# A change to a kernel

A Trainium2 kernel in raw Bass for eight cores. Each change is traced through the code before it is run; then its result is given, and at the end why.

## The inputs

The reference program's inputs, by name, type and shape, before any split over the cores:

~~~text
x: float32 [8, 112, 512]
ctx_2048: float32 [8, 375, 512]
mask_Bx1xSxS2_ff0: float32 [8, 1, 112, 375]
L0_xattn_ln1_scale: float32 [512]
L0_xattn_ln1_offset: float32 [512]
L0_xattn_wq1: float32 [512, 2048]
L0_xattn_bq1: float32 [2048]
L0_xattn_wk1: float32 [512, 2048]
L0_xattn_bk1: float32 [2048]
L0_xattn_wv1: float32 [512, 2048]
L0_xattn_bv1: float32 [2048]
L0_xattn_wo1: float32 [2048, 512]
L0_xattn_bo1: float32 [512]
L0_xattn_bias_k1: float32 [1, 1, 16, 128]
L0_xattn_bias_v1: float32 [1, 1, 16, 128]
L0_xattn_ln2_scale: float32 [512]
L0_xattn_ln2_offset: float32 [512]
L0_xattn_wq2: float32 [512, 2048]
L0_xattn_bq2: float32 [2048]
L0_xattn_wk2: float32 [512, 2048]
L0_xattn_bk2: float32 [2048]
L0_xattn_wv2: float32 [512, 2048]
L0_xattn_bv2: float32 [2048]
L0_xattn_wo2: float32 [2048, 512]
L0_xattn_bo2: float32 [512]
L0_xattn_bias_k2: float32 [1, 1, 16, 128]
L0_xattn_bias_v2: float32 [1, 1, 16, 128]
L0_xattn_ln_mlp_scale: float32 [512]
L0_xattn_ln_mlp_offset: float32 [512]
L0_xattn_w_fc1: float32 [512, 2048]
L0_xattn_b_fc1: float32 [2048]
L0_xattn_w_fc2: float32 [2048, 512]
L0_xattn_b_fc2: float32 [512]
L1_xattn_Wq: float32 [512, 512]
L1_xattn_bq: float32 [512]
L1_xattn_Wk: float32 [512, 128]
L1_xattn_bk: float32 [128]
L1_xattn_Wv: float32 [512, 128]
L1_xattn_bv: float32 [128]
L1_xattn_Wo: float32 [512, 512]
L1_xattn_bo: float32 [512]
L1_xattn_gamma: float32 [512]
L1_xattn_beta: float32 [512]
~~~

## The kernel

This version passes the check below. Parts that the changes do not touch are left out, as marked.

~~~python
from contextlib import ExitStack
import numpy as np
import concourse.bass as bass
from concourse import mybir
from concourse.alu_op_type import AluOpType as ALU
F32 = mybir.dt.float32
F32R = mybir.dt.float32r
ACT = mybir.ActivationFunctionType
AX = mybir.AxisListType
CORES = 8
P = 128
S, D = 112, 512
T = 375
T1 = T + 1
C = D // P
LAYERS = 2
H, HD = 16, 128
HG = 4
G = H // HG
GROUPS = LAYERS * G
TILES = [(0, 128), (128, 128), (256, T1 - 256)]
NT = len(TILES)
F = 2048
MG = F // D
# ... lines 25 to 31 stand in the diff
SCALE1 = float(HS) ** -0.5
EPS0, EPS1 = 1e-5, 1e-6
LN_STEPS = 6
PASSES = ((0, 0), (0, 1), (1, 0))
RAW = 3
KT = 6
PR = 4
PS = 3
TB = 4
P_BK, P_BV, P_BIASK = (i * LAYERS * H for i in range(3))
P_NORM = 3 * LAYERS * H
P_FC1 = P_NORM + 3 * 2 * C
P_BK1 = P_FC1 + F // P
P_BV1 = P_BK1 + PAIRS
P_LOW1 = P_BV1 + 1
P_BLOW1 = P_LOW1 + 1
P_ALL = P_BLOW1 + PAIRS
BODY_BLOCKS = [
# ... lines 50 to 58 left out
FIRST_BLOCKS = [("K", 0), ("V", 0), ("Q", 0), ("K", 1)]
LAST_BLOCKS = [("A", 2), ("A", 3), ("B", 0), ("B", 1), ("B", 2), ("B", 3), ("LQ", 0), ("LO", 0)]
BLOCKS = FIRST_BLOCKS + sum(BODY_BLOCKS, []) + LAST_BLOCKS
BLOCK = {name: b for b, name in enumerate(BLOCKS)}
SLOT = {"K": 0, "Q": 1, "O": 2, "V": 3}
LAST_SLOT = {("K1", 0): 0, ("A", 0): 1, ("A", 1): 3, ("A", 2): 2, ("A", 3): 0, ("B", 0): 1, ("B", 1): 3, ("B", 2): 2, ("B", 3): 0,
             ("LQ", 0): 1, ("LO", 0): 3}
# ... lines 66 to 87 stand in the diff
    return "w_lo", 4 * DVE_BLOCKS.index(name) + chunk + 1
def slot_of(name):
    return LAST_SLOT.get(name, SLOT.get(name[0]))
def projections():
    order = [("V", 0, i) for i in range(NT)] + [("Q", 0, 0)]
    for w in range(GROUPS):
        n = w + 1
        keys = [("K", n, h) for h in range(HG)]
        if w % G:
            order += [("V", w, i) for i in range(NT)]
        if w == GROUPS - 1:
            order += [("K1", 0, c) for c in range(PAIRS)]
        elif w % G == 0:
            order += keys[:3] + [("Q", n, 0)] + keys[3:]
        elif w % G == G - 1:
# ... lines 103 to 106 left out
NUMBER = {name: n for n, name in enumerate(projections())}
# ... lines 108 to 124 left out
def build(nc, x_d, first_d, mask_d, w_d, wv_d, par_d, pick_d, rows_d, qrow_d, vrow_d, gb_d, out_d):
    st = ExitStack()
    with st:
        def sb(name, shape, dt=F32):
            return st.enter_context(nc.sbuf_tensor(name, shape, dt))
        def sem(name):
            return st.enter_context(nc.semaphore(name))
        def f32(ap):
            return ap.bitcast(F32)
        def after(eng, s, count):
            if count > 0:
                eng.wait_ge(s, count)
        bank = [st.enter_context(nc.psum_tensor(f"bank{i}", [P, 512], F32)) for i in range(8)]
        proj, s_ps, t_ps, o_ps, y_ps = bank[0:3], bank[3:5], bank[5], bank[6], bank[7]
        x_sb = sb("x_sb", [S, D])
        hn = sb("hn", [S, D])
        hT = sb("hT", [P, C, S])
# ... lines 142 to 150 left out
        par = sb("par", [P, P_ALL])
        p_all = sb("p_all", [P, PS * J * PW])
        pT_s = sb("pT_s", [P, 2, 2, NT * S], F32R)
        qT_s = sb("qT_s", [P, 2, HG, S], F32R)
        q_sb = sb("q_sb", [S, D])
        q_row = sb("q_row", [S, D])
        wide = sb("wide", [P, HG, S])
        oT_s = sb("oT_s", [P, 2, HG, S], F32R)
        bo = sb("bo", [S, 4, D])
        gb = bo[:, 0:2, :]
        ident = sb("ident", [P, P])
        pick = sb("pick", [P, PICK], F32R)
        wv_s = sb("wv_s", [P, 2, C * P], F32R)
        v_wide = sb("v_wide", [P, NT, KV, 2 * HS])
        mask_sb = sb("mask_sb", [S, T])
# ... lines 166 to 174 left out
        zsum1 = sb("zsum1", [S, J, KV])
        p_sb = p_all[0:S, :].rearrange("p (s t) -> p s t", s=PS * J)
        first = p_all[:, 0:C * (T + D)].rearrange("p (c n) -> p c n", c=C)
        vbias_in = p_all[0:GROUPS, C * (T + D):C * (T + D) + 2 * D].rearrange("p (k n) -> p k n", k=2)
        wv_raw = p_all[:, PR * PW:PR * PW + C * P]
        pick_raw = p_all[:, PR * PW + C * P:PR * PW + C * P + PICK]
        kT_flat = kT_s[:, :, :, :].rearrange("p s l t -> p (s l t)")
        kh_all = kT_flat[:, 0:KV * T1].rearrange("p (c a t) -> p c a t", c=PAIRS, a=2)
        k1_high = kT_flat[:, KV * T1:(KV + 2) * T1].rearrange("p (s t) -> p s t", s=2)
        qh_all = v_s[:, :, :, :].rearrange("p l i n -> p (l i n)")[:, 0:PAIRS * J * S].rearrange(
            "p (c j q) -> p c j q", c=PAIRS, j=J)
        g_s = v_s[:, :, :, :].rearrange("p l i n -> p (l i n)")[:, 0:4 * HG * S].rearrange(
            "p (s l f q) -> p s l f q", s=2, l=2, f=HG)
        f_sb = ctx_raw[0:S, 0:2 * D].rearrange("p (s n) -> p s n", s=2)
        g32 = [wide, hT]
# ... lines 190 to 198 stand in the diff
        pv_ps = (o_ps, y_ps)
# ... lines 200 to 209 stand in the diff
        k0_mm, k0_out = sem("k0_mm"), sem("k0_out")
        w_loaded = [sem(f"w_loaded{i}") for i in range(RAW)]
        vbias_loaded, wv_loaded, pick_loaded, mask_loaded, gb_loaded = (
            sem(n) for n in ("vbias_loaded", "wv_loaded", "pick_loaded", "mask_loaded", "gb_loaded"))
        v_row = sem("v_row")
        v1_mm, v1_out = sem("v1_mm"), sem("v1_out")
        proj_mm, qt_mm, s_mm, t_mm, pv_mm, y_mm, ht_mm, gt_mm, fc2_mm, pick_mm, s1_mm, t1_mm, pv1_mm, z_mm = (
            sem(n) for n in ("proj_mm", "qt_mm", "s_mm", "t_mm", "pv_mm", "y_mm", "ht_mm", "gt_mm", "fc2_mm", "pick_mm",
                             "s1_mm", "t1_mm", "pv1_mm", "z_mm"))
        (w_hi, ctx_hi, k_hi, v_hi, exp_done, pt_hi, o_hi, q_hi, ht_act, hb_hi, wv_hi, pick_out, k1_hi, gelu_done,
         o_part, qh_act, exp1, pt1_act, z_out) = (
# ... lines 221 to 232 stand in the diff
            eng.wait_ge(by_name[s], count)
        def weight_parts(name, chunk):
# ... lines 235 to 243 stand in the diff
            if w:
                eng.wait_ge(proj_mm, NUMBER["K", w, h] + 1)
            else:
                eng.wait_ge(k0_mm, h + 1)
        def weights(name, lo):
            return w_split[:, slot_of(name), lo, :].rearrange("p (c n) -> p c n", c=4)
        block = st.enter_context(nc.Block())
        @block.sync
        def _(sp):
            for i, cs in enumerate((slice(0, 1), slice(1, 2), slice(2, 4))):
                sp.dma_start(first[:, cs, :], first_d[:, cs, :]).then_inc(first_loaded[i], 16)
            sp.dma_start(par[:, :], par_d).then_inc(par_loaded, 16)
            sp.dma_start(x_sb[:, :], x_d).then_inc(x_loaded, 16)
            def load_query_row(w):
                if w:
                    sp.wait_ge(proj_out, NUMBER["Q", w - 1, 0] + 1)
                sp.dma_start(q_row[:, :], qrow_d[w:w + 1, :].partition_broadcast(S)).then_inc(q_row_loaded, 16)
            def load(b):
# ... lines 262 to 264 left out
                if b > RAW:
                    wait_low(sp, BLOCKS[b - RAW])
                sp.dma_start(w_raw[:, b % RAW, :], w_d[b - 1]).then_inc(w_loaded[b % RAW], 16)
# ... lines 268 to 270 left out
            sp.dma_start(vbias_in, vrow_d).then_inc(vbias_loaded, 16)
            load(3)
            sp.dma_start(bo[:, :, :], rows_d.partition_broadcast(S)).then_inc(rows_loaded, 16)
            for b in range(RAW + 1, RAW + 4):
                load(b)
            sp.wait_ge(ctx_lo, C)
            wait_low(sp, ("K", 0))
            sp.dma_start(wv_raw, wv_d).then_inc(wv_loaded, 16)
            sp.dma_start(pick_raw, pick_d).then_inc(pick_loaded, 16)
            sp.dma_start(mask_sb[:, :], mask_d).then_inc(mask_loaded, 16)
            for b in range(RAW + 4, len(BLOCKS)):
# ... lines 282 to 291 stand in the diff
            pool.memset(ident[:, :], 0.0).then_inc(pool_step, 1)
            pool.memset(f32(ctx_s[:, :, :, 0:1]), 0.0).then_inc(consts, 1)
            pool.memset(rstd[:, 3:4], -0.5).then_inc(consts, 1)
            pool.wait_ge(pool_step, 1)
            pool.affine_select(out=ident[:, :], in_=ident[:, :], compare_op=ALU.not_equal, fill=1.0, base=0,
                               pattern=[[-1, P]], channel_multiplier=1).then_inc(consts, 1)
            pool.wait_ge(par_loaded, 16)
            bias_k = par[:, P_BIASK:P_BIASK + LAYERS * H]
            pool.tensor_copy(kbias_s[:, 0, :], bias_k).then_inc(kbias, 1)
            pool.wait_ge(kbias, 1)
            pool.tensor_tensor(kbias_s[:, 1, :], bias_k, f32(kbias_s[:, 0, :]), ALU.subtract).then_inc(kbias, 1)
            pool.wait_ge(kbias, 2)
            def key_columns(w):
                for h in range(HG):
                    n = HG * w + h
                    after(pool, s_mm, n - KT + 1)
                    pool.tensor_copy(kT_s[:, n % KT, :, 0:1], f32(kbias_s[:, :, n:n + 1])).then_inc(k_col, 1)
# ... lines 309 to 365 left out
            pool.wait_ge(t_mm, HG * GROUPS)
            pool.memset(p_sb[:, 0:PR, T:T1], 0.0).then_inc(pads, 1)
            pool.memset(f32(kh_all[:, :, :, 0:1]), 0.0).then_inc(pads, 1)
            for a in range(2):
                other = slice((1 - a) * 4 * HS, (2 - a) * 4 * HS)
                pool.wait_ge(pads, 5 + a)
                pool.memset(f32(kh_all[other, :, a, 1:T1]), 0.0).then_inc(pads, 1)
            pool.wait_ge(pads, 7)
            pool.wait_ge(g_lo, MG)
            split(("LQ", 0))
            add_bias_row(3)
            b = BLOCK["LO", 0]
            pool.wait_ge(w_loaded[b % RAW], loads(b))
            for c in range(4):
                hi, _, full = weight_parts(("LO", 0), c)
                pool.tensor_copy(hi, full).then_inc(last_hi, 1)
            for c in range(4):
# ... lines 383 to 388 stand in the diff
            def split(b, c):
                name = BLOCKS[b]
                if b and c == 0:
                    act.wait_ge(w_loaded[b % RAW], loads(b))
                    if release(name):
                        s, count = release(name)
                        act.wait_ge(by_name[s], count)
                hi, _, full = weight_parts(name, c)
                act.activation(hi, full, ACT.Copy).then_inc(w_hi, 1)
            def key_hi(w, h):
                n = HG * w + h
                wait_keys(act, w, h)
                after(act, s_mm, n - KT + 1)
                act.activation(kT_s[:, n % KT, 0, 1:T1], keys_out(w, h)[:, 1:T1], ACT.Identity,
                               bias=par[:, P_BK + n:P_BK + n + 1]).then_inc(k_hi, 1)
            def value_hi(w, i):
                rows = TILES[i][1]
# ... lines 406 to 408 left out
            def exps(w, h):
# ... lines 410 to 414 left out
                act.activation(p_sb[:, n % PR, 0:T1], s_ps[n % 2][0:S, 0:T1], ACT.Exp, bias=nmax[:, n % PR:n % PR + 1],
                               accum_out=zsum[:, n % PR:n % PR + 1]).then_inc(exp_done, 1)
# ... lines 417 to 436 left out
            def input_hi(times):
                act.wait_ge(ht_mm, times + 1)
                at = P_NORM + times * 2 * C
                for c in range(2):
                    act.activation(hT[:, c, :], t_ps[:, c * S:(c + 1) * S], ACT.Identity, scale=par[:, at + c:at + c + 1],
                                   bias=par[:, at + C + c:at + C + c + 1]).then_inc(ht_act, 1)
# ... lines 443 to 546 left out
            def keys1_hi(c):
# ... lines 548 to 553 left out
                act.activation(k1_high[:, c % 2, 1:T1], proj[n % 3][:, 1:T1], ACT.Identity, scale=par[:, P_LOW1:P_LOW1 + 1],
                               bias=par[:, P_BLOW1 + c:P_BLOW1 + c + 1]).then_inc(k1_hi, 1)
# ... lines 556 to 558 left out
            def gelus(m):
                act.wait_ge(gt_mm, m + 1)
                after(act, g_lo, m - 1)
                for f in range(HG):
                    act.activation(g32[m % 2][:, f, :], (t_ps, o_ps)[m % 2][:, f * S:(f + 1) * S], ACT.Gelu,
                                   bias=par[:, P_FC1 + HG * m + f:P_FC1 + HG * m + f + 1]).then_inc(gelu_done, 1)
# ... lines 565 to 621 left out
            gelus(2)
            split_all(("B", 3))
            gelus(3)
            load_table(1, ACT.Exp)
            split_all(("LQ", 0))
            for half in range(2):
# ... lines 628 to 674 stand in the diff
            def product(out, pairs, part=None, weight=None):
                for i in part or range(len(pairs)):
                    l, r = pairs[i]
                    if weight:
                        wait_low(pe, weight, i)
                    for k, (a, b) in enumerate(PASSES):
                        mm = pe.matmul(out, l(a), r(b), start=(i == 0 and k == 0),
                                       stop=(i == len(pairs) - 1 and k == len(PASSES) - 1))
                return mm
            def projection(name, rows, cols, pairs, part=None, weight=None):
                n = NUMBER[name]
                if part is None or 0 in part:
                    assert n == done[0]
                    after(pe, proj_out, n - 2)
                mm = product(proj[n % 3][0:rows, 0:cols], pairs, part, weight)
                if part is None or len(pairs) - 1 in part:
                    mm.then_inc(proj_mm, 1)
# ... lines 692 to 696 left out
            def values(w, i, part=None):
                first, rows = TILES[i]
# ... lines 699 to 733 left out
            def head_out(w, h):
# ... lines 735 to 742 left out
                out, first = pv_ps[h // 2], h % 2 * 2 * S
# ... lines 744 to 850 left out
            def values1(t, part=range(C)):
                rows = P if t < NT - 1 else T - (NT - 1) * P
                if t == 0 and 0 in part:
                    pe.wait_ge(wv_lo, 1)
                    pe.wait_ge(exp_done, HG * GROUPS)
                mm = product(v1_ps[t][0:rows, :], [
                    (lambda l, c=c: ctx_s[:, l, c, 1 + t * P:1 + t * P + rows],
                     lambda l, c=c: wv_s[:, l, c * P:(c + 1) * P]) for c in range(C)], part)
                if C - 1 in part:
                    mm.then_inc(v1_mm, 1)
# ... lines 861 to 868 left out
            def fc2_part(m, f, half):
                cols = slice(half * D // 2, (half + 1) * D // 2)
# ... lines 871 to 937 left out
            values1(0)
# ... lines 939 to 946 left out
            fc1_turn(3)
            fc2(1)
            fc2(2)
            fc2(3)
            def turn_x(half):
                pe.wait_ge(y_add, GROUPS + half + 1)
# ... lines 953 to 961 stand in the diff
                        if c % 2 == 0:
                            pe.wait_ge(hb_lo, 2 * (LAYERS + 1) + c // 2 + 1)
                        wait_low(pe, ("LQ", 0), c)
# ... lines 965 to 1091 stand in the diff
                dve.wait_ge(s_hi, count)
                dve.tensor_tensor(out_lo, full, f32(out_hi), ALU.subtract).then_inc(s_lo, 1)
            def split(b, c):
                if BLOCKS[b] in DVE_BLOCKS:
                    hi, lo, full = weight_parts(BLOCKS[b], c)
                    low(hi, lo, full, w_hi, 4 * b + c + 1, w_lo)
            def key_lo(w, h):
                n = HG * w + h
                dve.wait_ge(k_hi, n + 1)
                dve.scalar_tensor_tensor(kT_s[:, n % KT, 1, 1:T1], keys_out(w, h)[:, 1:T1],
                                         par[:, P_BK + n:P_BK + n + 1], f32(kT_s[:, n % KT, 0, 1:T1]),
                                         ALU.add, ALU.subtract).then_inc(proj_out if w else k0_out, 1)
            def value_lo(w, i):
                rows = TILES[i][1]
                low(v_s[0:rows, 0, i, :], v_s[0:rows, 1, i, :], proj[NUMBER["V", w, i] % 3][0:rows, :], v_hi, NT * w + i + 1, proj_out)
# ... lines 1107 to 1120 left out
            def heads_add(w, pair):
                dve.wait_ge(o_part, 2 * w + pair + 1)
                for h in range(2 * pair, 2 * pair + 2):
                    first, bias = h % 2 * 2 * S, P_BV + HG * w + h
# ... lines 1125 to 1293 left out
            def keys1_lo(c):
                n = NUMBER["K1", 0, c]
                dve.wait_ge(k1_hi, c + 1)
                for a in range(2):
                    rows = slice(4 * a * HS, 4 * (a + 1) * HS)
# ... lines 1299 to 1301 left out
            def values1_out(t):
# ... lines 1303 to 1305 left out
                rows = P if t < NT - 1 else T - (NT - 1) * P
# ... lines 1307 to 1395 left out
            for half in range(2):
                cols = slice(half * D // 2, (half + 1) * D // 2)
                dve.wait_ge(fc2_mm, MG + half)
                if half == 0:
                    dve.wait_ge(bo_add, 3)
                    dve.wait_ge(y_add, GROUPS)
                dve.tensor_tensor(x_sb[:, cols], x_sb[:, cols], f2_ps[half][0:S, 0:D // 2], ALU.add).then_inc(y_add, 1)
            for half in range(2):
                cs = slice(2 * half, 2 * half + 2)
                low(hb_s[:, 0, cs, :], hb_s[:, 1, cs, :], (t_ps, y_ps)[half][:, 0:2 * S].rearrange("p (c q) -> p c q", c=2),
# ... lines 1406 to 1482 stand in the diff
            dve.bn_aggr(mv[:, :], stats_halves[:, :, :]).then_inc(ln_step, 2)
            dve.wait_ge(ln_step, base + 2)
            dve.tensor_scalar(rstd[:, 0:1], mv[:, 1:2], EPS1, None, ALU.add).then_inc(ln_step, 1)
            dve.wait_ge(gb_loaded, 16)
            dve.scalar_tensor_tensor(x_sb[:, :], x_sb[:, :], mv[:, 0:1], gb[:, 0, :], ALU.subtract, ALU.mult).then_inc(fin, 1)
            inverse_deviation(3)
            dve.wait_ge(fin, 1)
            for half in range(2):
                cols = slice(half * D // 2, (half + 1) * D // 2)
                dve.scalar_tensor_tensor(x_sb[:, cols], x_sb[:, cols], rstd[:, 1:2], gb[:, 1, cols], ALU.mult, ALU.add).then_inc(fin, 1)
def lay_out(a):
    f = {k: np.asarray(v) for k, v in a.items()}
    def w_in(w):
        return w.reshape(C, P, -1).transpose(1, 0, 2).reshape(P, -1)
    L = lambda name, i: f[f"L0_xattn_{name}{i + 1}"]
# ... lines 1498 to 1515 left out
    par = [col(L(n, i)) for n in ("bk", "bv", "bias_k") for i in range(LAYERS)]
# ... lines 1517 to 1520 left out
    for a in range(2):
        rows = slice((4 * a + 2) * HS, 4 * (a + 1) * HS)
# ... lines 1523 to 1525 left out
    pick = np.zeros((PAIRS, 2, HS, PICK), np.float32)
# ... lines 1527 to 1557 left out
~~~

## The check

Each version is built for the chip and then run in the instruction-level simulator with its race detector on. The run must end, and the outputs must be finite and agree with the reference within bounds. A version can fail by a data race, a semaphore race, a deadlock, NaN or inf, wrong values, a read of memory that it has not written, or a refusal by the build. The simulator fills memory that was never written with NaN and refuses most reads of bytes that still belong to an earlier tile.

## Change 1, to the kernel above

~~~diff
--- before.py
+++ after.py
@@ -25,7 +25,8 @@
 KV, HS = 8, 16
 J = 4
 PAIRS = KV // 2
-ORDER = [2 * p + a for a in range(2) for p in range(PAIRS)]
+UNITS = [(jp, a, cp) for jp in range(2) for a in range(2) for cp in range(2)]
+LAST = len(UNITS) - 1
 PICK = HS + PAIRS * P
 PW = NT * P
 SCALE0 = float(HD) ** -0.5
@@ -66,22 +67,18 @@
 POOL_BLOCKS = [name for name in BLOCKS if name in (("Q", 0), ("A", 1), ("A", 2), ("LQ", 0), ("LO", 0)) or name[0] == "O"
                or name[0] == "Q" and name[1] % G]
 DVE_BLOCKS = [name for name in BLOCKS if name not in POOL_BLOCKS]
-PT_TILES = 16
+PT_TILES = 12
 PT_EARLY = 14
 RAW_FREE = 4 * D
+HEADS1 = (slice(0, 2), slice(2, 3), slice(3, 4))
 assert BLOCK["LO", 0] % RAW == 0
-WHOLE = 2
-PICKED = [(0, 0), (1, 0), (0, 1), (1, 1), (2, WHOLE), (3, WHOLE)]
-QH_ACT = [(0, 0), (1, 1), (3, WHOLE)]
-QH_DVE = [(1, 0), (0, 1), (2, WHOLE)]
-PICK_COLS = [slice(0, 2), slice(2, 4), slice(0, 4)]
-PT_ACT = [(k, t) for k in range(KV) for t in range(NT) if t == 0 or t == 2 and k % 4 == 3]
-PT_DVE = [(k, t) for k in range(KV) for t in range(NT) if (k, t) not in PT_ACT]
-def pt_tile(k, t):
-    n = NT * k + t
-    return n if n < PT_TILES else (n - PT_TILES) % J * NT + (n - PT_TILES) // J
-def pt_free(k, t):
-    return max(0, (NT * k + t - PT_TILES) // J + 1)
+PICKED = [(c, jp) for jp in range(2) for c in range(PAIRS)]
+QH_ACT = [(c, jp) for c, jp in PICKED if c % 2 == 0]
+QH_DVE = [(c, jp) for c, jp in PICKED if c % 2]
+PT_ACT = [(u, t) for u in range(len(UNITS)) for t in range(NT) if t == 0 or t == 2 and u % 4 == 3]
+PT_DVE = [(u, t) for u in range(len(UNITS)) for t in range(NT) if (u, t) not in PT_ACT]
+def pt_free(u, t):
+    return NT * ((u - PT_TILES // NT) // 2) + t + 1
 def low_count(name, chunk):
     if name in POOL_BLOCKS:
         return "w_lo_pool", 4 * POOL_BLOCKS.index(name) + chunk + 1
@@ -190,9 +187,6 @@
         raw_flat = w_raw[:, :, :].rearrange("p s n -> p (s n)")
         pT1 = [raw_flat[:, RAW_FREE + i * J * S:RAW_FREE + (i + 1) * J * S] for i in range(PT_EARLY - NT - 2)] + [
             ctx_raw[:, i * J * S:(i + 1) * J * S] for i in range(NT)]
-        for i, home in ((2, hT), (5, wide)):
-            pT1.insert(i, home[:, :, :].rearrange("p j q -> p (j q)"))
-        pT1 += [raw_flat[:, i * J * S:(i + 1) * J * S] for i in range(PT_TILES - PT_EARLY)]
         z_sb = hT
         rz_wide = q_sb[:, :].rearrange("s (j k d) -> s j k d", j=J, k=KV)
         k0_ps = (s_ps[0], s_ps[1], o_ps, y_ps)
@@ -200,10 +194,11 @@
         f2_ps = (y_ps, s_ps[0])
         q1_ps = (t_ps, y_ps)
         q1_out = (proj[NUMBER["Q1", 0, 0] % 3], proj[(NUMBER["Q1", 0, 0] + 1) % 3])
+        z1_ps = (t_ps, s_ps[0])
         y1_ps = (y_ps, s_ps[1])
         v1_ps = (s_ps[1][:, 0:P], o_ps[:, 0:P], o_ps[:, P:2 * P])
         s1_ps = (s_ps[0], s_ps[1], y_ps)
-        t1_ps = (proj[0], proj[1], proj[2], t_ps)
+        pick_ps = (proj[0], proj[1], proj[2], t_ps)
         x_loaded, par_loaded, out_stored, rows_loaded, q_row_loaded = (
             sem(n) for n in ("x_loaded", "par_loaded", "out_stored", "rows_loaded", "q_row_loaded"))
         first_loaded = [sem(f"first_loaded{i}") for i in range(3)]
@@ -221,12 +216,12 @@
             sem(n) for n in ("w_hi", "ctx_hi", "k_hi", "v_hi", "exp_done", "pt_hi", "o_hi", "q_hi", "ht_act", "hb_hi",
                              "wv_hi", "pick_out", "k1_hi", "gelu_done", "o_part", "qh_act", "exp1", "pt1_act", "z_out"))
         (w_lo, ctx_lo, proj_out, max_done, z_inv, p_norm, pt_lo, o_add, o_lo, q_lo, y_add, ln_step, hn_out, ht_dve,
-         hb_lo, wv_lo, g_hi, g_lo, max1_done, pt1_dve, z1_inv, z_wide, o_norm, fin, k1_lo, qh_dve, half_stats) = (
+         hb_lo, wv_lo, g_hi, g_lo, max1_done, pt1_dve, z1_inv, o_norm, fin, k1_lo, qh_dve, half_stats) = (
             sem(n) for n in ("w_lo", "ctx_lo", "proj_out", "max_done", "z_inv", "p_norm", "pt_lo", "o_add", "o_lo",                              "q_lo", "y_add", "ln_step", "hn_out", "ht_dve", "hb_lo", "wv_lo", "g_hi", "g_lo", "max1_done",
-                             "pt1_dve", "z1_inv", "z_wide", "o_norm", "fin",
+                             "pt1_dve", "z1_inv", "o_norm", "fin",
                              "k1_lo", "qh_dve", "half_stats"))
-        consts, pool_step, kbias, k_col, root, bo_add, pads, w_lo_pool, last_hi = (
-            sem(n) for n in ("consts", "pool_step", "kbias", "k_col", "root", "bo_add", "pads", "w_lo_pool", "last_hi"))
+        consts, pool_step, kbias, k_col, root, bo_add, pads, w_lo_pool, last_hi, z_wide = (
+            sem(n) for n in ("consts", "pool_step", "kbias", "k_col", "root", "bo_add", "pads", "w_lo_pool", "last_hi", "z_wide"))
         by_name = {"k0_mm": k0_mm, "proj_mm": proj_mm, "y_mm": y_mm, "fc2_mm": fc2_mm, "w_lo": w_lo, "w_lo_pool": w_lo_pool}
         def wait_low(eng, name, chunk=3):
             s, count = low_count(name, chunk)
@@ -235,9 +230,17 @@
             b, cols = BLOCK[name], slice(chunk * D, (chunk + 1) * D)
             full = w_raw[:, b % RAW, cols] if b else first[:, chunk, T:T + D]
             return w_split[:, slot_of(name), 0, cols], w_split[:, slot_of(name), 1, cols], full
-        def pick_out_ps(c, part):
-            n, cols = PICKED.index((c, part)) % TB, PICK_COLS[part]
-            return t1_ps[n][:, 0:(cols.stop - cols.start) * S].rearrange("p (j q) -> p j q", q=S)
+        def pick_out_ps(c, jp):
+            return pick_ps[PICKED.index((c, jp)) % TB][:, 0:2 * S].rearrange("p (j q) -> p j q", q=S)
+        def wait_probs(eng, u, t):
+            if (u, t) in PT_ACT:
+                eng.wait_ge(pt1_act, PT_ACT.index((u, t)) + 1)
+            else:
+                eng.wait_ge(pt1_dve, PT_DVE.index((u, t)) + 1)
+        def unit_item(u, i):
+            jp, a, cp = UNITS[u]
+            c, j = 2 * cp + i // 2, 2 * jp + i % 2
+            return c, a, j, u % PS * J + i
         def keys_out(w, h):
             return proj[NUMBER["K", w, h] % 3] if w else k0_ps[h]
         def wait_keys(eng, w, h):
@@ -282,10 +285,8 @@
                 load(b)
             sp.wait_ge(bo_add, 2)
             sp.dma_start(gb, gb_d.partition_broadcast(S)).then_inc(gb_loaded, 16)
-            for half in range(2):
-                cols = slice(half * D // 2, (half + 1) * D // 2)
-                sp.wait_ge(fin, half + 2)
-                sp.dma_start(out_d[:, cols], x_sb[:, cols]).then_inc(out_stored, 16)
+            sp.wait_ge(fin, 2)
+            sp.dma_start(out_d[:, 0:D // 2], x_sb[:, 0:D // 2]).then_inc(out_stored, 16)
             sp.wait_ge(out_stored, 32)
         @block.gpsimd
         def _(pool):
@@ -383,6 +384,10 @@
                 hi, lo, full = weight_parts(("LO", 0), c)
                 pool.wait_ge(last_hi, c + 1)
                 pool.tensor_tensor(lo, full, f32(hi), ALU.subtract).then_inc(w_lo_pool, 1)
+            for jp in range(2):
+                js = slice(2 * jp, 2 * jp + 2)
+                pool.wait_ge(z1_inv, jp + 1)
+                pool.tensor_copy(rz_wide[:, js, :, :], zsum1[:, js, :].unsqueeze(3).broadcast_to([S, 2, KV, HS])).then_inc(z_wide, 1)
             inverse_root(3)
         @block.scalar
         def _(act):
@@ -628,47 +633,62 @@
                 act.wait_ge(ht_mm, 4 + half)
                 act.activation(hb_s[:, 0, 2 * half:2 * half + 2, :], q1_ps[half][:, 0:2 * S].rearrange("p (c q) -> p c q", c=2),
                                ACT.Copy).then_inc(hb_hi, 1)
-            for half in range(2):
+            def queries1_hi(half):
                 act.wait_ge(qt_mm, GROUPS + half + 1)
                 act.activation(qT_s[:, 0, 2 * half:2 * half + 2, :], q1_ps[half][:, 0:2 * S].rearrange("p (j q) -> p j q", j=2),
                                ACT.Copy, scale=SCALE1).then_inc(q_hi, 1)
-            def picked_out(c, part):
-                act.wait_ge(pick_mm, PICKED.index((c, part)) + 1)
-                act.activation(qh_all[:, c, PICK_COLS[part]], pick_out_ps(c, part), ACT.Copy).then_inc(qh_act, 1)
-            def exps1(k, js):
-                for j in js:
-                    act.wait_ge(max1_done, J * k + j + 1)
-                    i = k % PS * J + j
+            def picked_out(c, jp):
+                act.wait_ge(pick_mm, PICKED.index((c, jp)) + 1)
+                act.activation(qh_all[:, c, 2 * jp:2 * jp + 2], pick_out_ps(c, jp), ACT.Copy).then_inc(qh_act, 1)
+            def exps1(u, items):
+                for n in items:
+                    c, a, j, i = unit_item(u, n)
+                    act.wait_ge(max1_done, J * u + n + 1)
                     act.activation(p_sb[:, i, 0:T], p_sb[:, i, 0:T], ACT.Exp, bias=nmax1[:, i:i + 1], scale=-1.0,
-                                   accum_out=zsum1[:, j, ORDER[k]:ORDER[k] + 1]).then_inc(exp1, 1)
-            def probs1_out(k, t):
-                if (k, t) in PT_ACT:
-                    act.wait_ge(t1_mm, NT * k + t + 1)
-                    after(act, pv1_mm, pt_free(k, t))
-                    if pt_tile(k, t) >= PT_EARLY:
-                        wait_low(act, BLOCKS[-1])
-                    act.activation(pT1[pt_tile(k, t)], t1_ps[(NT * k + t) % TB][:, 0:J * S], ACT.Copy).then_inc(pt1_act, 1)
+                                   accum_out=zsum1[:, j, 2 * c + a:2 * c + a + 1]).then_inc(exp1, 1)
+            def probs1_out(u, t):
+                if (u, t) in PT_ACT:
+                    act.wait_ge(t1_mm, NT * u + t + 1)
+                    after(act, pv1_mm, pt_free(u, t))
+                    act.activation(pT1[(NT * u + t) % PT_TILES], proj[t][:, 0:J * S], ACT.Copy).then_inc(pt1_act, 1)
+            def sums1_out(jp):
+                act.wait_ge(z_mm, jp + 1)
+                act.activation(z_sb[:, 2 * jp:2 * jp + 2, :], z1_ps[jp][:, 0:2 * S].rearrange("p (j q) -> p j q", j=2), ACT.Copy
+                               ).then_inc(z_out, 1)
+            def heads1_hi(part):
+                js = HEADS1[part]
+                act.wait_ge(o_norm, part + 1)
+                act.activation(oT_s[:, 0, js, :], wide[:, js, :], ACT.Identity, bias=par[:, P_BV1:P_BV1 + 1]).then_inc(o_hi, 1)
+            queries1_hi(0)
             picked_out(0, 0)
-            picked_out(1, 1)
-            exps1(0, range(J))
-            picked_out(3, WHOLE)
-            exps1(1, range(J))
+            queries1_hi(1)
+            exps1(0, range(0, 1))
+            picked_out(2, 0)
+            exps1(0, range(1, 3))
+            picked_out(0, 1)
+            exps1(0, range(3, 4))
+            exps1(1, range(0, 2))
+            picked_out(2, 1)
+            exps1(1, range(2, 4))
             for name in BLOCKS[-RAW:-1]:
                 wait_low(act, name)
-            for k in range(KV):
-                probs1_out(k, 0)
-                if k + 2 < KV:
-                    exps1(k + 2, range(0, 3))
-                probs1_out(k, 1)
-                if k + 2 < KV:
-                    exps1(k + 2, range(3, J))
-                probs1_out(k, 2)
-            act.wait_ge(z_mm, 1)
-            act.activation(z_sb[:, :, :], s_ps[0][:, 0:J * S].rearrange("p (j q) -> p j q", j=J), ACT.Copy).then_inc(z_out, 1)
-            for half in range(2):
-                js = slice(2 * half, 2 * half + 2)
-                act.wait_ge(o_norm, half + 1)
-                act.activation(oT_s[:, 0, js], wide[:, js, :], ACT.Identity, bias=par[:, P_BV1:P_BV1 + 1]).then_inc(o_hi, 1)
+            for u in range(len(UNITS)):
+                if u == 5:
+                    sums1_out(0)
+                probs1_out(u, 0)
+                if u + 2 <= LAST:
+                    exps1(u + 2, range(0, 3))
+                if u == 5:
+                    heads1_hi(0)
+                probs1_out(u, 1)
+                if u + 2 <= LAST:
+                    exps1(u + 2, range(3, J))
+                probs1_out(u, 2)
+            sums1_out(1)
+            heads1_hi(1)
+            heads1_hi(2)
+            act.wait_ge(fin, 3)
+            act.dma_start(out_d[:, D // 2:D], x_sb[:, D // 2:D]).then_inc(out_stored, 16)
         @block.tensor
         def _(pe):
             done = [0]
@@ -953,9 +973,9 @@
                 for c in range(2 * half, 2 * half + 2):
                     mm = pe.transpose(q1_ps[half][:, c % 2 * S:(c % 2 + 1) * S], x_sb[:, c * P:(c + 1) * P], ident[0:S, 0:S])
                 mm.then_inc(ht_mm, 1)
-            def queries1(half):
+            def queries1(half, part=range(C)):
                 cols = slice(half * D // 2, (half + 1) * D // 2)
-                for c in range(C):
+                for c in part:
                     if half == 0:
                         if c == 0:
                             pe.wait_ge(proj_out, NUMBER["Q1", 0, 0])
@@ -965,127 +985,150 @@
                     for k, (a, b) in enumerate(PASSES):
                         mm = pe.matmul(q1_out[half][0:S, 0:D // 2], hb_s[:, a, c, :], weights(("LQ", 0), b)[:, c, cols],
                                        start=(c + k == 0), stop=(c == C - 1 and k == 2))
-                mm.then_inc(proj_mm, 1)
+                if C - 1 in part:
+                    mm.then_inc(proj_mm, 1)
             def queries1_turn(half):
                 pe.wait_ge(proj_out, NUMBER["Q1", 0, 0] + half + 1)
                 for j in range(2 * half, 2 * half + 2):
                     mm = pe.transpose(q1_ps[half][:, j % 2 * S:(j % 2 + 1) * S], q_sb[:, j * P:(j + 1) * P], ident[0:S, 0:S])
                 mm.then_inc(qt_mm, 1)
-            def picked(c, part):
-                if (c, part) in QH_ACT:
-                    pe.wait_ge(qh_act, QH_ACT.index((c, part)) + 1)
+            def picked(c, jp):
+                if (c, jp) in QH_ACT:
+                    pe.wait_ge(qh_act, QH_ACT.index((c, jp)) + 1)
                 else:
-                    pe.wait_ge(qh_dve, QH_DVE.index((c, part)) + 1)
-            def pick_pair(c, part):
-                n = PICKED.index((c, part))
+                    pe.wait_ge(qh_dve, QH_DVE.index((c, jp)) + 1)
+            def pick_pair(c, jp):
+                n = PICKED.index((c, jp))
                 if n == 0:
                     pe.wait_ge(pick_out, 1)
-                    pe.wait_ge(q_lo, GROUPS + 1)
-                    pe.wait_ge(proj_out, NUMBER["Q1", 0, 0] + 2)
-                elif n == 2:
-                    pe.wait_ge(q_lo, GROUPS + 2)
-                elif n >= TB:
+                if c == 0:
+                    pe.wait_ge(q_lo, GROUPS + jp + 1)
+                if n < 2:
+                    pe.wait_ge(proj_out, NUMBER["Q1", 0, 0] + n + 1)
+                if n >= TB:
                     picked(*PICKED[n - TB])
                 for l in range(2):
                     first = c * P + HS * (1 - l)
-                    mm = pe.matmul(pick_out_ps(c, part), pick[:, first:first + P], qT_s[:, l, PICK_COLS[part], :],
+                    mm = pe.matmul(pick_out_ps(c, jp), pick[:, first:first + P], qT_s[:, l, 2 * jp:2 * jp + 2, :],
                                    start=(l == 0), stop=(l == 1))
                 mm.then_inc(pick_mm, 1)
-            def scores1(k, j):
-                c, a = ORDER[k] // 2, ORDER[k] % 2
-                n = J * k + j
-                if c < 2 and j % 2 == 0:
+            def scores1(u, n):
+                c, a, j, _ = unit_item(u, n)
+                k = J * u + n
+                if n % 2 == 0:
                     picked(c, j // 2)
-                elif c >= 2 and j == 0:
-                    picked(c, WHOLE)
-                if n == 0:
+                if k == 0:
                     pe.wait_ge(proj_out, NUMBER["K1", 0, PAIRS - 1] + 1)
                     pe.wait_ge(pads, 7)
-                if n == 1:
+                if k == 1:
                     pe.wait_ge(v1_out, 1)
-                after(pe, max1_done, n - 2)
-                pe.matmul(s1_ps[n % 3][0:S, 0:T1], qh_all[:, c, j, :], kh_all[:, c, a, :],
+                after(pe, max1_done, k - 2)
+                pe.matmul(s1_ps[k % 3][0:S, 0:T1], qh_all[:, c, j, :], kh_all[:, c, a, :],
                           start=True, stop=True).then_inc(s1_mm, 1)
-            def turned_out(k, t):
-                if (k, t) in PT_ACT:
-                    pe.wait_ge(pt1_act, PT_ACT.index((k, t)) + 1)
+            def probs1_turn(u, t):
+                if t == 0:
+                    pe.wait_ge(exp1, J * (u + 1))
+                if u:
+                    wait_probs(pe, u - 1, t)
                 else:
-                    pe.wait_ge(pt1_dve, PT_DVE.index((k, t)) + 1)
-            def probs1_turn(k, t):
-                n = NT * k + t
-                if t == 0:
-                    pe.wait_ge(exp1, J * (k + 1))
-                if n >= TB:
-                    turned_out((n - TB) // NT, (n - TB) % NT)
-                else:
-                    for m in range(n, len(PICKED), TB):
+                    for m in range(t, len(PICKED), TB):
                         picked(*PICKED[m])
-                for j in range(J):
-                    mm = pe.transpose(t1_ps[n % TB][:, j * S:(j + 1) * S], p_sb[:, k % PS * J + j, t * P:(t + 1) * P],
+                for n in range(J):
+                    mm = pe.transpose(proj[t][:, n * S:(n + 1) * S], p_sb[:, unit_item(u, n)[3], t * P:(t + 1) * P],
                                       ident[0:S, 0:S])
                 mm.then_inc(t1_mm, 1)
-            def heads1_out(half, t):
-                if half == 0 and t == 0:
+            def heads1_out(jp, a):
+                if jp + a == 0:
                     pe.wait_ge(v1_out, NT)
-                for k in range(PAIRS * half, PAIRS * (half + 1)):
-                    turned_out(k, t)
-                rows = P if t < NT - 1 else T - (NT - 1) * P
-                for c in range(PAIRS):
-                    k = PAIRS * half + c
-                    mm = pe.matmul(o_ps[2 * HS * c:2 * HS * (c + 1), 0:J * S], v_wide[0:rows, t, ORDER[k], :],
-                                   pT1[pt_tile(k, t)][0:rows, :], start=(half == 0 and t == 0), stop=(half == 1 and t == NT - 1))
-                mm.then_inc(pv1_mm, 1)
+                if jp == 1 and a == 0:
+                    pe.wait_ge(o_norm, 1)
+                first = 2 * (2 * jp + a)
+                for t in range(NT):
+                    wait_probs(pe, first, t)
+                    wait_probs(pe, first + 1, t)
+                    rows = P if t < NT - 1 else T - (NT - 1) * P
+                    for c in range(PAIRS):
+                        n = NT * (first + c // 2) + t
+                        mm = pe.matmul(o_ps[2 * HS * c:2 * HS * (c + 1), 2 * jp * S:2 * (jp + 1) * S], v_wide[0:rows, t, 2 * c + a, :],
+                                       pT1[n % PT_TILES][0:rows, c % 2 * 2 * S:(c % 2 + 1) * 2 * S],
+                                       start=(a + t == 0), stop=(a == 1 and t == NT - 1))
+                    mm.then_inc(pv1_mm, 1)
+            def sums1_turn(jp):
+                pe.wait_ge(z_wide, jp + 1)
+                if jp == 0:
+                    picked(*PICKED[-1])
+                else:
+                    pe.wait_ge(max1_done, J * len(UNITS))
+                for j in range(2 * jp, 2 * jp + 2):
+                    mm = pe.transpose(z1_ps[jp][:, j % 2 * S:(j % 2 + 1) * S], q_sb[:, j * P:(j + 1) * P], ident[0:S, 0:S])
+                mm.then_inc(z_mm, 1)
+            def out1_first():
+                for h in range(2):
+                    for l, r in PASSES:
+                        if h + l + r == 0:
+                            pe.wait_ge(o_hi, 2 * GROUPS + 1)
+                            pe.wait_ge(o_lo, 2 * GROUPS + 1)
+                        if r:
+                            wait_low(pe, ("LO", 0), h)
+                        mm = pe.matmul(t_ps[0:S, :], oT_s[:, l, h, :], weights(("LO", 0), r)[:, h, :],
+                                       start=(h + l + r == 0), stop=(h == 1 and l == 1))
+                mm.then_inc(y_mm, 1)
+            def out1_last():
+                passes = [(0, r, half, h) for h in (2, 3) for half in range(2) for r in range(2)] + [
+                    (1, 0, half, h) for half in range(2) for h in (2, 3)]
+                for l, r, half, h in passes:
+                    if half + r == 0:
+                        if l == 0 or h == 2:
+                            pe.wait_ge(o_lo if l else o_hi, 2 * GROUPS + h)
+                        else:
+                            pe.wait_ge(o_lo, 2 * GROUPS + 3)
+                    if r:
+                        wait_low(pe, ("LO", 0), h)
+                    cols = slice(half * D // 2, (half + 1) * D // 2)
+                    mm = pe.matmul(y1_ps[half][0:S, 0:D // 2], oT_s[:, l, h, :], weights(("LO", 0), r)[:, h, cols],
+                                   start=(l + r == 0 and h == 2), stop=(l == 1 and h == 3))
+                    if l == 1 and h == 3:
+                        mm.then_inc(y_mm, 1)
             turn_x(0)
             values1(1, range(0, 2))
             turn_x(1)
             values1(1, range(2, 4))
             queries1(0)
-            queries1(1)
+            queries1(1, range(0, 2))
             queries1_turn(0)
-            values1(2, range(0, 2))
-            queries1_turn(1)
+            queries1(1, range(2, 4))
+            values1(2, range(0, 1))
             pick_pair(0, 0)
             pick_pair(1, 0)
-            values1(2, range(2, 4))
-            pick_pair(0, 1)
+            queries1_turn(1)
+            pick_pair(2, 0)
             scores1(0, 0)
             scores1(0, 1)
+            pick_pair(3, 0)
+            values1(2, range(1, 4))
+            scores1(0, 2)
+            pick_pair(0, 1)
             pick_pair(1, 1)
-            scores1(0, 2)
             scores1(0, 3)
-            pick_pair(2, WHOLE)
-            pick_pair(3, WHOLE)
-            for j in range(J):
-                scores1(1, j)
-            for k in range(KV):
-                for j in range(J):
-                    if k + 2 < KV:
-                        scores1(k + 2, j)
-                    if j < NT:
-                        probs1_turn(k, j)
-                    if k == PAIRS + 1 and j == 1:
-                        heads1_out(0, 1)
-                if k in (PAIRS, PAIRS + 1):
-                    heads1_out(0, 2 * (k - PAIRS))
-            pe.wait_ge(z_wide, 1)
-            for j in range(J):
-                mm = pe.transpose(s_ps[0][:, j * S:(j + 1) * S], q_sb[:, j * P:(j + 1) * P], ident[0:S, 0:S])
-            mm.then_inc(z_mm, 1)
-            for t in range(NT):
-                heads1_out(1, t)
-            for half in range(2):
-                cols = slice(half * D // 2, (half + 1) * D // 2)
-                for h in range(HG):
-                    if half == 0 and h % 2 == 0:
-                        pe.wait_ge(o_lo, 2 * GROUPS + h // 2 + 1)
-                    if half == 0 and h == 0:
-                        pe.wait_ge(max1_done, J * KV)
-                    for l, r in PASSES:
-                        if half == 0 and r:
-                            wait_low(pe, ("LO", 0), h)
-                        mm = pe.matmul(y1_ps[half][0:S, 0:D // 2], oT_s[:, l, h, :], weights(("LO", 0), r)[:, h, cols],
-                                       start=(h == 0 and l + r == 0), stop=(h == HG - 1 and l == 1))
-                mm.then_inc(y_mm, 1)
+            pick_pair(2, 1)
+            pick_pair(3, 1)
+            for n in range(J):
+                scores1(1, n)
+            for u in range(len(UNITS)):
+                for n in range(J):
+                    if u + 2 <= LAST:
+                        scores1(u + 2, n)
+                    if n < NT:
+                        probs1_turn(u, n)
+                if u in (2, 4, 6):
+                    heads1_out(*divmod(u // 2 - 1, 2))
+                if u == 4:
+                    sums1_turn(0)
+                if u == 6:
+                    out1_first()
+            sums1_turn(1)
+            heads1_out(1, 1)
+            out1_last()
         @block.vector
         def _(dve):
             def low(out_hi, out_lo, full, s_hi, count, s_lo):
@@ -1406,77 +1449,98 @@
                     hb_hi, 2 * (LAYERS + 1) + half + 1, hb_lo)
             n = NUMBER["Q1", 0, 0]
             dve.wait_ge(q_row_loaded, 16 * (GROUPS + 1))
-            for half in range(2):
+            def queries1_out(half):
                 cols = slice(half * D // 2, (half + 1) * D // 2)
                 dve.wait_ge(proj_mm, n + half + 1)
                 dve.tensor_tensor(q_sb[:, cols], q1_out[half][0:S, 0:D // 2], q_row[:, cols], ALU.add).then_inc(proj_out, 1)
-            for half in range(2):
+            def queries1_lo(half):
                 js = slice(2 * half, 2 * half + 2)
                 dve.wait_ge(q_hi, GROUPS + half + 1)
                 dve.scalar_tensor_tensor(qT_s[:, 1, js, :], q1_ps[half][:, 0:2 * S].rearrange("p (j q) -> p j q", j=2), SCALE1,
                                          f32(qT_s[:, 0, js, :]), ALU.mult, ALU.subtract).then_inc(q_lo, 1)
-            def picked_out(c, part):
-                dve.wait_ge(pick_mm, PICKED.index((c, part)) + 1)
-                dve.tensor_copy(qh_all[:, c, PICK_COLS[part]], pick_out_ps(c, part)).then_inc(qh_dve, 1)
-            def masked(k, js):
-                if k == 0:
+            def picked_out(c, jp):
+                dve.wait_ge(pick_mm, PICKED.index((c, jp)) + 1)
+                dve.tensor_copy(qh_all[:, c, 2 * jp:2 * jp + 2], pick_out_ps(c, jp)).then_inc(qh_dve, 1)
+            def masked(u, items):
+                if u + items[0] == 0:
                     dve.wait_ge(mask_loaded, 16)
                     dve.wait_ge(pads, 4)
-                after(dve, t1_mm, NT * (k - PS + 1))
-                for j in js:
-                    i = k % PS * J + j
-                    n = J * k + j
-                    dve.wait_ge(s1_mm, n + 1)
-                    dve.tensor_tensor_reduce(p_sb[:, i, 0:T], s1_ps[n % 3][0:S, 1:T1], mask_sb[:, :], -1.0, 3.4e38,
+                after(dve, t1_mm, NT * (u - PS + 1))
+                for n in items:
+                    i, k = unit_item(u, n)[3], J * u + n
+                    dve.wait_ge(s1_mm, k + 1)
+                    dve.tensor_tensor_reduce(p_sb[:, i, 0:T], s1_ps[k % 3][0:S, 1:T1], mask_sb[:, :], -1.0, 3.4e38,
                                              ALU.add, ALU.min, nmax1[:, i:i + 1]).then_inc(max1_done, 1)
-            def probs1_out(k, t):
-                if (k, t) in PT_DVE:
-                    dve.wait_ge(t1_mm, NT * k + t + 1)
-                    after(dve, pv1_mm, pt_free(k, t))
-                    if pt_tile(k, t) >= PT_EARLY:
-                        wait_low(dve, BLOCKS[-1])
-                    dve.tensor_copy(pT1[pt_tile(k, t)], t1_ps[(NT * k + t) % TB][:, 0:J * S]).then_inc(pt1_dve, 1)
+            def probs1_out(u, t):
+                if (u, t) in PT_DVE:
+                    dve.wait_ge(t1_mm, NT * u + t + 1)
+                    after(dve, pv1_mm, pt_free(u, t))
+                    dve.tensor_copy(pT1[(NT * u + t) % PT_TILES], proj[t][:, 0:J * S]).then_inc(pt1_dve, 1)
+            def sums1_inverse(jp):
+                js = slice(2 * jp, 2 * jp + 2)
+                dve.wait_ge(exp1, 4 * J * (jp + 1))
+                if jp == 0:
+                    dve.wait_ge(qt_mm, GROUPS + 2)
+                dve.reciprocal(zsum1[:, js, :], zsum1[:, js, :]).then_inc(z1_inv, 1)
+            def heads1_norm(part):
+                js = HEADS1[part]
+                dve.wait_ge(z_out, 1 if part == 0 else 2)
+                dve.wait_ge(pv1_mm, 2 * NT if part == 0 else 4 * NT)
+                dve.tensor_tensor(wide[:, js, :], o_ps[:, js.start * S:js.stop * S].rearrange("p (j q) -> p j q", q=S),
+                                  z_sb[:, js, :], ALU.mult).then_inc(o_norm, 1)
+            def heads1_lo(part):
+                js = HEADS1[part]
+                dve.wait_ge(o_hi, 2 * GROUPS + part + 1)
+                dve.scalar_tensor_tensor(oT_s[:, 1, js], wide[:, js, :], par[:, P_BV1:P_BV1 + 1], f32(oT_s[:, 0, js]),
+                                         ALU.add, ALU.subtract).then_inc(o_lo, 1)
+            queries1_out(0)
+            queries1_lo(0)
             picked_out(1, 0)
-            picked_out(0, 1)
-            masked(0, range(J))
-            picked_out(2, WHOLE)
-            masked(1, range(J))
+            queries1_out(1)
+            masked(0, range(0, 2))
+            queries1_lo(1)
+            picked_out(3, 0)
+            masked(0, range(2, 3))
+            picked_out(1, 1)
+            masked(0, range(3, 4))
+            masked(1, range(0, 1))
+            picked_out(3, 1)
+            masked(1, range(1, 4))
             values1_out(1)
             values1_out(2)
             for name in BLOCKS[-RAW:-1]:
                 wait_low(dve, name)
-            for k in range(KV):
-                if k == KV - 1:
-                    dve.wait_ge(exp1, J * KV)
-                    dve.reciprocal(zsum1[:, :, :], zsum1[:, :, :]).then_inc(z1_inv, 1)
-                    dve.wait_ge(z1_inv, 1)
-                    dve.tensor_copy(rz_wide, zsum1[:, :, :].unsqueeze(3).broadcast_to([S, J, KV, HS])).then_inc(z_wide, 1)
-                if k + 2 < KV:
-                    masked(k + 2, range(0, 2))
-                probs1_out(k, 0)
-                probs1_out(k, 1)
-                if k + 2 < KV:
-                    masked(k + 2, range(2, J))
-                probs1_out(k, 2)
-            dve.wait_ge(z_out, 1)
-            dve.wait_ge(pv1_mm, 2 * NT)
-            for half in range(2):
-                js = slice(2 * half, 2 * half + 2)
-                dve.tensor_tensor(wide[:, js, :], o_ps[:, 2 * half * S:2 * (half + 1) * S].rearrange("p (j q) -> p j q", j=2),
-                                  z_sb[:, js, :], ALU.mult).then_inc(o_norm, 1)
-            for half in range(2):
-                js = slice(2 * half, 2 * half + 2)
-                dve.wait_ge(o_hi, 2 * GROUPS + half + 1)
-                dve.scalar_tensor_tensor(oT_s[:, 1, js], wide[:, js, :], par[:, P_BV1:P_BV1 + 1], f32(oT_s[:, 0, js]),
-                                         ALU.add, ALU.subtract).then_inc(o_lo, 1)
+            for u in range(len(UNITS)):
+                if u == LAST:
+                    sums1_inverse(1)
+                if u + 2 <= LAST:
+                    masked(u + 2, range(0, 2))
+                if u == 5:
+                    heads1_norm(0)
+                probs1_out(u, 0)
+                probs1_out(u, 1)
+                if u + 2 <= LAST:
+                    masked(u + 2, range(2, J))
+                if u == 3:
+                    sums1_inverse(0)
+                if u == 5:
+                    heads1_lo(0)
+                probs1_out(u, 2)
+            dve.wait_ge(y_mm, GROUPS + 1)
+            dve.wait_ge(bo_add, 4)
+            dve.wait_ge(y_add, GROUPS + 2)
+            dve.tensor_tensor(x_sb[:, :], x_sb[:, :], t_ps[0:S, :], ALU.add).then_inc(y_add, 1)
+            heads1_norm(1)
+            heads1_norm(2)
+            heads1_lo(1)
+            heads1_lo(2)
             for half in range(2):
                 cols = slice(half * D // 2, (half + 1) * D // 2)
-                dve.wait_ge(y_mm, GROUPS + half + 1)
+                dve.wait_ge(y_mm, GROUPS + half + 2)
                 if half == 0:
-                    dve.wait_ge(bo_add, 4)
-                    dve.wait_ge(y_add, GROUPS + 2)
+                    dve.wait_ge(y_add, GROUPS + 3)
                 dve.tensor_tensor(x_sb[:, cols], x_sb[:, cols], y1_ps[half][0:S, 0:D // 2], ALU.add).then_inc(y_add, 1)
-                dve.wait_ge(y_add, GROUPS + half + 3)
+                dve.wait_ge(y_add, GROUPS + half + 4)
                 dve.bn_stats(stats_halves[:, half, :], x_sb[:, cols]).then_inc(half_stats, 1)
             base = LN_STEPS * 3
             dve.wait_ge(half_stats, 2)
~~~

### Trace

1. The diff, hunk by hunk.
   - Constants: `ORDER` becomes `UNITS` (8 units of `(jp, a, cp)`). `PT_TILES` goes from 16 to 12, `HEADS1` is new, and `PICKED` becomes 8 two-head picks. `pt_free` is rewritten.
   - `pT1` loses the `hT`, `wide` and first-raw-slot tiles. `z1_ps = (t_ps, s_ps[0])` is new, and `pick_ps` replaces `t1_ps`.
   - `z_wide` moves to the Pool list of semaphores. `wait_probs` and `unit_item` are added.
   - Sync stores only the left half of the output, and ACT stores the right half.
   - Pool broadcasts `zsum1` into `rz_wide` (over `q_sb`).
   - ACT, PE and DVE get reordered second-attention streams: queries, picks, scores, turns, heads, sums and output projection.

2. Tile count of `pT1`: 14 - 3 - 2 = 9 raw tiles plus 3 in `ctx_raw` gives 12, equal to `PT_TILES`. The raw tiles end at 2048 + 9·448 = 6080 of 6144 columns. They lie outside the first raw slot, which belongs to LO.

3. Is a `pT1` tile overwritten too early? Unit 4 reuses unit 0's tiles, with `pt_free(4, t)` = t + 1. `heads1_out(0, 0)` raises `pv1_mm` once per t, after the last matmul of that t. Unit 5 has the same count, and unit 6 gets 4 + t, from `heads1_out(0, 1)`. Units 0 to 3 give at most 0, so no wait is made. The counts fit.

4. Numbers for the query section. Let n0 = `NUMBER["Q1", 0, 0]`. The part of `projections` that places it is left out, so n0 stays symbolic. `queries1(0)` waits for `proj_out` ≥ n0. On DVE `queries1_out(0)` then makes it n0 + 1, and `queries1_out(1)` makes it n0 + 2. The two waits in `queries1_turn` use n0 + half + 1, which agrees with that count.

5. PE order through the start of the picks: `queries1(0)`, `queries1(1, range(0, 2))`, `queries1_turn(0)`, `queries1(1, range(2, 4))`, `values1(2, range(0, 1))`, `pick_pair(0, 0)`, `pick_pair(1, 0)`, `queries1_turn(1)`.
   - `queries1_turn(0)` needs `proj_out` ≥ n0 + 1, given by DVE's first call.
   - It writes `t_ps`. The earlier readers there are closed by the `hb_lo` waits inside `queries1(0)`, and `hb_lo` itself follows `hb_hi`.
   - `queries1(1, range(2, 4))` raises `proj_mm` to n0 + 2.

6. `pick_pair(0, 0)`: n = 0. It waits for `pick_out`, `q_lo` ≥ GROUPS + 1 and `proj_out` ≥ n0 + 1. ACT's `queries1_hi(0)` follows `qt_mm` = GROUPS + 1, and DVE's `queries1_lo(0)` follows `q_hi`. All are reachable. `pick_mm` becomes 1.

7. `pick_pair(1, 0)`: `PICKED` lists jp outermost, so its index is n = 1. The line `if n < 2: pe.wait_ge(proj_out, NUMBER["Q1", 0, 0] + n + 1)` asks for n0 + 2. That value comes from `queries1_out(1)`. Does DVE reach it?

8. DVE order in this part: `queries1_out(0)`, `queries1_lo(0)`, `picked_out(1, 0)`, `queries1_out(1)`. `picked_out(1, 0)` begins with `dve.wait_ge(pick_mm, PICKED.index((c, jp)) + 1)`, which is `pick_mm` ≥ 2. The second increment is the `mm.then_inc(pick_mm, 1)` at the end of `pick_pair(1, 0)`.
   So PE waits for `proj_out` n0 + 2 before that pick, and DVE waits for that pick before producing n0 + 2. The DVE queue is strict FIFO (the Trainium skill's page "TensorE: Matmul & The Clock Gate"), and its waits are taken in program order.

9. Can another increment break the cycle? The second `pick_mm` comes only from the second pick, since `pick_pair` is its visible source and `picked_out` counts it from zero. For `proj_out`, the old version waited for n0 + half + 1 before turning each half of `q_sb`, so an extra increment would have let a turn read its half before it was written. ACT increments neither in this section. Its next items are `picked_out(0, 0)`, which passes at `pick_mm` 1, and `queries1_hi(1)`, which waits for `qt_mm` GROUPS + 2 behind the stalled PE. Pool waits on `z1_inv`. Nothing frees PE or DVE.

10. Remaining places, past that point. `scores1(0, 2)` writes `s1_ps[2]` = `y_ps`. Its waits are `picked(1, 0)` and whatever PE passed earlier; `after(pe, max1_done, 0)` does nothing. The `q_lo` ≥ GROUPS + 2 wait stands in `pick_pair(0, 1)`, issued afterwards. DVE's `queries1_lo(1)`, which reads `y_ps`, comes after `masked(0, range(0, 2))`. No printed line orders that read before the score write, so this is a possible race on one bank, reached only if step 8 were passed.

11. Sums and heads. `sums1_inverse(0)` waits for `exp1` ≥ 16, which units 0 to 3 supply by ACT's trip u = 1. It also waits for `qt_mm` GROUPS + 2 before Pool overwrites `q_sb`, so the turned queries are safe. `heads1_out(1, 0)` opens a new group in `o_ps` after `o_norm` ≥ 1, when the first pair of heads has been read.

12. Output. `out1_first` takes `t_ps` after `o_hi`, which follows `z_out` through `o_norm`. `y_mm` runs GROUPS + 1, then + 2 and + 3, as DVE expects. Two 16-count stores meet `out_stored` ≥ 32.

13. Ranking. The cycle of steps 7 and 8 holds on every schedule and comes before the first score. The `y_ps` race lies behind it. The run is expected to stop with PE at `pick_pair(1, 0)` and DVE at `picked_out(1, 0)`, waiting on each other: a deadlock.

Verdict before the run: it deadlocks (chance of passing: 2 in 100).

### Result

The version deadlocked.

~~~text
DeadlockException: Deadlock detected!
simulate(): machine quiescent with 34 timeline(s) still parked — deadlock:
  core 0 I-1241: parked on SemWait { wait: SyncWait { sync_type: semaphore, id: 122, ant_name: Some("qt_mm"), wait_mode: sem_ge_imm, wait_value: Some(10), wait_reg: None }, receive_overhead_ns: 8 }
  core 0 I-165: parked on SemWait { wait: SyncWait { sync_type: semaphore, id: 176, ant_name: Some("fin"), wait_mode: sem_ge_imm, wait_value: Some(2), wait_reg: None }, receive_overhead_ns: 0 }
  core 0 I-3480: parked on SemWait { wait: SyncWait { sync_type: semaphore, id: 156, ant_name: Some("proj_out"), wait_mode: sem_ge_imm, wait_value: Some(70), wait_reg: None }, receive_overhead_ns: 29 }
[cut]
~~~

## Trying a fix

Steps 7 and 8 hold: PE lacks `proj_out` 70, ACT `qt_mm` 10 = GROUPS + 2; the DVE line is cut. Hence n0 = 68, so `q1_out[1]` is `proj[0]`, pick 0's bank: pick 0 needs n0 + 2, produced before `picked_out(1, 0)`. Step 10's `y_ps` write needs `q_lo`.

~~~diff
--- before.py
+++ after.py
@@ -1004,6 +1004,6 @@
                 if c == 0:
                     pe.wait_ge(q_lo, GROUPS + jp + 1)
-                if n < 2:
-                    pe.wait_ge(proj_out, NUMBER["Q1", 0, 0] + n + 1)
+                if n == 0:
+                    pe.wait_ge(proj_out, NUMBER["Q1", 0, 0] + 2)
                 if n >= TB:
                     picked(*PICKED[n - TB])
@@ -1023,4 +1023,6 @@
                 if k == 1:
                     pe.wait_ge(v1_out, 1)
+                if k == 2:
+                    pe.wait_ge(q_lo, GROUPS + 2)
                 after(pe, max1_done, k - 2)
                 pe.matmul(s1_ps[k % 3][0:S, 0:T1], qh_all[:, c, j, :], kh_all[:, c, a, :],
@@ -1496,6 +1498,6 @@
             queries1_out(0)
             queries1_lo(0)
+            queries1_out(1)
             picked_out(1, 0)
-            queries1_out(1)
             masked(0, range(0, 2))
             queries1_lo(1)
~~~

`queries1_out(1)` needs only projections issued before the picks, so the cycle is gone and `proj[0]` is read before pick 0 overwrites it. `q_lo` GROUPS + 2 needs only `scores1(0, 0)` and `scores1(0, 1)` beforehand, so the third score cannot block it. Bank reuse, `pv1_mm` and `y_mm` counts agree in the printed lines. The main risk is a second fault in the rearranged tail or resting on left-out code. Chance of passing: 83 in 100.

The patched version passed the check.

The run confirms that the patched order ends with correct values and no reported race; it was not run on a chip. The patch cures the fault. It gives up the overlap of pick 0 with the second half's add, which was not safe, since both use `proj[0]`; pick 1 already waited for that add in the change. No run tested the bank wait or the `k == 2` wait alone. Both uses of "needs only" in the forecast are false. `queries1_out(1)` also stands behind `queries1_lo(0)` in DVE's queue, which needs `queries1_turn(0)` on PE and `queries1_hi(0)` on ACT; both come before the picks. `q_lo` GROUPS + 2 also needs `queries1_turn(1)` on PE and `queries1_hi(1)` on ACT.

## Why change 1 failed

The rule comes from the code: a wait must not stand ahead, in queue order, of the work that leads to its own increment. Before the change PE also waited for both query halves, but DVE made both before any pick copy.

A second rule, also from the code, concerns the banks: a write to a bank needs a wait that covers the last read of its old contents. For pick 0 the earlier wait for both halves supplied it; the change lowered that wait to one half. The printed message reports the deadlock, not this fault.

A chip would hang too (not run): the Trainium skill's "Debugging Trainium Hangs" lists unsatisfiable semaphore waits as a cause.

The trace in hindsight. The verdict was right. Steps 7 and 8 decided it, and 9 matches where ACT was parked.

Step 4 kept n0 symbolic because lines are left out; the message fixes it. Step 9's place for Pool is not shown in the cut message.

Missed by the trace: in the same section, pick 0 writes the second query half's bank, ordered only after the first half's read, while DVE stalled before reading the second. The bank follows only from n0.

Step 10's `y_ps` doubt was not reached in the failing run. The code supports it, and it covers the read in ACT's `queries1_hi(1)` as well. The patched version does not have it: `if k == 2:` waits for `q_lo` GROUPS + 2, which implies `q_hi`.

To carry over. When two engines' streams are interleaved more finely, list each engine's waits in queue order and check that no wait precedes the work that leads to its own increment. Then recompute which bank each rotated index names before matching a wait to it.
